# A change to a kernel

A Trainium2 kernel in Tile. Each change is traced through the code before it is run; then its result is given, and at the end why.

## The inputs

From the reference program:

~~~python
kernel_name = 'mk_perceiver_d1_seqx_r2_a373e8'
~~~

The reference program's inputs, by name, type and shape:

~~~text
x: float32 [8, 64, 512]
ctx_1024: float32 [8, 1601, 512]
mask_BxS2_if0: int32 [8, 1601]
L0_xattn_Wk: float32 [512, 512]
L0_xattn_bk: float32 [512]
L0_xattn_Wv: float32 [512, 512]
L0_xattn_bv: float32 [512]
L0_xattn_Wq: float32 [512, 512]
L0_xattn_bq: float32 [512]
L0_xattn_Woff: float32 [80, 512]
L0_xattn_boff: float32 [80]
L0_xattn_Wo: float32 [512, 512]
L0_xattn_bo: float32 [512]
L0_attn_log_A: float32 [512]
L0_attn_W_B: float32 [512, 512]
L0_attn_b_B: float32 [512]
L0_attn_W_C: float32 [512, 512]
L0_attn_b_C: float32 [512]
L0_attn_W_D: float32 [512, 512]
L0_attn_b_D: float32 [512]
L0_attn_log_dt: float32 [1]
L0_ffn_router_weight: float32 [16, 512]
L0_ffn_router_bias: float32 [16]
L0_ffn_w_gate: float32 [16, 256, 512]
L0_ffn_w_up: float32 [16, 256, 512]
L0_ffn_w_down: float32 [16, 512, 256]
~~~

## The kernel

This version passes the check below. Parts that the changes do not touch are left out, as marked.

~~~python
import math
from contextlib import ExitStack, contextmanager
import ml_dtypes
import numpy as np
import concourse.bass as bass
import concourse.bacc as bacc
import concourse.tile as tile
from concourse import mybir
from concourse.bass_utils import run_bass_kernel_spmd
from concourse.masks import make_identity
from concourse._compat import with_exitstack
F32 = mybir.dt.float32
F32R = mybir.dt.float32r
BF16 = mybir.dt.bfloat16
F16 = mybir.dt.float16
I32 = mybir.dt.int32
U32 = mybir.dt.uint32
AF = mybir.ActivationFunctionType
ALU = mybir.AluOpType
AX = mybir.AxisListType
PSUM = bass.MemoryType.PSUM
P = 128
B, Q, D = 8, 64, 512
T = B * Q
H, HD, NK = 16, 32, 5
S = 1601
NC = D // P
NT = T // P
HT = T // 2
E, I = 16, 256
LO_POS, HI_POS = 96, 1569
NQ = NK * Q
BLOCKS = [3, 3, 3, 2, 2, 2] + [1] * 4 + [0] * 6
ORDER = [0, 6, 1, 7, 2, 8, 3, 9, 4, 5]
UNITS = [r for r in ORDER for _ in range(BLOCKS[r])]
NU = len(UNITS)
FEW = [10, 11, 12, 13]
CAP = 32
VP = 5
WAT = 7
ROWS = "AAPAPAPA", "APAPADDA"
KVAT = [0, 1, 2, 3, 5, 7]
PS = 3, 2
FEWAT = [3, 6, 10, 13]
NM = NU + len(FEW)
NOVER = 15
MAGIC = 12582912.0
NBLK = 13
class Work:
    def __init__(self, nc):
        self.nc = nc
    def split(self, hi, lo, src, lo_eng=None, hi_eng=None):
        nc = self.nc
        if hi_eng is None:
            self.hi = nc.scalar.copy(hi, src)
        else:
            self.hi = hi_eng.tensor_copy(hi, src)
        return (lo_eng or nc.vector).tensor_tensor(lo, src, hi, ALU.subtract)
    def mm3(self, out, lh, rh, steps, more_follow=False):
        n = len(steps)
        for i, k in enumerate(steps):
            lhi, llo = lh(k)
            rhi, rlo = rh(k)
            last = i == n - 1 and not more_follow
            self.nc.tensor.matmul(out, lhi, rlo, start=(i == 0), stop=False)
            self.nc.tensor.matmul(out, lhi, rhi, start=False, stop=False)
            mm = self.nc.tensor.matmul(out, llo, rhi, start=False, stop=last)
        return mm
def layernorms(nc, pool, xs, outs, tag, centred=None):
    V = nc.vector
    n = len(xs)
    mv = pool.tile([P, n, 2], F32, name=f"bmv{tag}", tag=f"bmv{n}")
    for i, x in enumerate(xs):
        st = pool.tile([P, 6], F32, name=f"bst{tag}{i}", tag="bst")
        V.bn_stats(st, x)
        V.bn_aggr(mv[:, i], st)
    if centred:
        for i, x in enumerate(xs):
            V.tensor_scalar(outs[i], x, mv[:, i, 0:1], None, ALU.subtract)
            centred(i, outs[i])
    ve = pool.tile([P, n], F32, name=f"ve{tag}", tag=f"ve{n}")
    V.tensor_scalar(ve, mv[:, :, 1], 1e-5, None, ALU.add)
    xh = pool.tile([P, n], F32, name=f"xh{tag}", tag=f"xh{n}")
    V.tensor_scalar(xh, ve, -0.5, None, ALU.mult)
    sh = pool.tile([P, n], I32, name=f"sh{tag}", tag=f"sh{n}")
    V.tensor_scalar(sh, ve.bitcast(I32), 1, None, ALU.arith_shift_right)
    y = pool.tile([P, n], F32, name=f"y{tag}", tag=f"y{n}")
    V.tensor_scalar(y.bitcast(I32), sh, -1.0, 1597463007.0, ALU.mult, ALU.add)
    t = pool.tile([P, n], F32, name=f"t{tag}", tag=f"t{n}")
    for _ in range(3):
        if n == 1:
            V.scalar_tensor_tensor(t, y, y, xh, ALU.mult, ALU.mult)
        else:
            V.tensor_tensor(t, y, y, ALU.mult)
            V.tensor_tensor(t, t, xh, ALU.mult)
        V.scalar_tensor_tensor(y, t, 1.5, y, ALU.add, ALU.mult)
    if not centred:
        for i, x in enumerate(xs):
            last = V.tensor_scalar(outs[i], x, mv[:, i, 0:1], y[:, i:i + 1], ALU.subtract, ALU.mult)
        return last
    return y
@with_exitstack
def tile_perceiver(ctx: ExitStack, tc: tile.TileContext, a, out, dbg=None):
    nc = tc.nc
    wk = Work(nc)
    dbg = dbg or {}
    V = nc.vector
    const = ctx.enter_context(tc.tile_pool(name="const", bufs=1))
    ident = const.tile([P, P], F32, name="ident")
    make_identity(nc, ident)
    xv = a["x"].rearrange("(t p) d -> p t d", p=P)
    cones = const.tile([P, 120], F32, name="cones")
    V.memset(cones, 1.0)
    farflag = const.tile([1, 1], I32, name="farflag")
    small = ctx.enter_context(tc.tile_pool(name="small", bufs=4))
    dram = ctx.enter_context(tc.tile_pool(name="dram", bufs=1, space=bass.MemoryType.DRAM))
    xn2d = dram.tile([T, D], F32, name="xn2d")
    ixd = dram.tile([NT, 2, 80, Q], F32, name="ixd")
    pools = {}
    def psum(stack, w, n):
        if w:
            pools["w"] = stack.enter_context(tc.tile_pool(name="psW", bufs=w, space=PSUM))
        pools["n"] = stack.enter_context(tc.tile_pool(name="psN", bufs=n, space=PSUM))
    def wide(nm):
        return pools["w"].tile([P, 1024], F32, name=nm, tag="w")
    def narrow(nm):
        return pools["n"].tile([P, 512], F32, name=nm, tag="n")
    def after(first, second):
        tc.add_manual_dep(second.ins, first.ins.name, mybir.DependencyInfo(
            mybir.DependencyClass.NoSync, mybir.DependencyReason.DATA), reason="order")
    @contextmanager
    def in_order(*engines):
        bb = nc.cur_bb.bb
        n = len(bb.instructions)
        yield
        prev = {}
        for i in bb.instructions[n:]:
            if i.engine in engines:
                if i.engine in prev:
                    tc.add_manual_dep(i, prev[i.engine], mybir.DependencyInfo(
                        mybir.DependencyClass.NoSync, mybir.DependencyReason.DATA), reason="order")
                prev[i.engine] = i.name
    def transposed(xn, hi, lo, tt, nm):
        ps = narrow(f"tr{nm}")
        for c in range(NC):
            nc.tensor.transpose(ps[:, c * P:(c + 1) * P], xn[:, c * P:(c + 1) * P], ident)
        v = ps.rearrange("p (c t) -> p c t", c=NC)
        return wk.split(hi[:, :, tt * P:(tt + 1) * P], lo[:, :, tt * P:(tt + 1) * P], v)
    def route_constants():
        c = {}
        for nm, sh, dtp in (("rbR", [P, E], F32), ("c_iota", [P, P], F32), ("c_tri", [P, 2, P], BF16),
                            ("c_jlt", [P, 4, 4], F32), ("c_ntok", [P, NT], F32), ("c_tok", [P, NT], F32),
                            ("c_idx", [P, P], F16), ("c_shift", [CAP, 4, P], BF16), ("c_few", [E, P], BF16),
                            ("c_rev", [1, E], BF16), ("c_c16", [P, P], BF16), ("c_rk", [E, 2, P], BF16),
                            ("c_ecol", [E, 1], BF16)):
            c[nm] = rt.tile(sh, dtp, name=nm)
            nc.sync.dma_start(c[nm], a[nm])
        return c
    rt = ctx.enter_context(tc.tile_pool(name="rt", bufs=1))
    pools["r"] = rt
    lg = rt.tile([P, NT, E], F32, name="lg")
    NK4 = NT * 4
    def r_(shape, nm, dtp=F32):
        return pools["r"].tile([P] + shape, dtp, name=nm, tag=nm)
    def route_half(h, rs, before=None):
        if h == 0:
            rs.update(rows=[], sc=r_([NT, E], "scs"), ch=r_([NT, 4, 4], "ch"), oh=r_([NT, 4, E], "oh", BF16),
                      msk=r_([NT, E], "msk", BF16), jblk=r_([NT, E], "jblk"), rank=r_([NT, E], "rank", BF16),
                      posk=r_([NT, 4], "posk"), R=r_([NK4, P], "R", F16))
        sc, ch, oh, msk, jblk, rank, posk = (rs[k] for k in ("sc", "ch", "oh", "msk", "jblk", "rank", "posk"))
        iot, tri = rs["c_iota"], rs["c_tri"]
        n2 = slice(2 * h, 2 * h + 2)
        def f_(shape, nm, dtp=F32):
            return rt.tile([P] + shape, dtp, name=f"{nm}{h}", tag=f"{nm}{h}")
        nc.scalar.activation(sc[:, n2], lg[:, n2], AF.Sigmoid)
        V.tensor_tensor(ch[:, n2].rearrange("p t g i -> p t (g i)"), sc[:, n2],
                        rs["rbR"][:, None, :].to_broadcast([P, 2, E]), ALU.add)
        chg = ch[:, n2].rearrange("p t g i -> p (t g) i")
        mx2 = f_([8, 2], "mx2")
        s3 = f_([8, 3], "s3")
        V.tensor_tensor(mx2, chg[:, :, 0:4:2], chg[:, :, 1:4:2], ALU.max)
        V.tensor_tensor(s3[:, :, 0:2], chg[:, :, 0:4:2], chg[:, :, 1:4:2], ALU.add)
        V.tensor_tensor(s3[:, :, 2:3], mx2[:, :, 0:1], mx2[:, :, 1:2], ALU.add)
        gs = f_([2, 4], "gs")
        V.tensor_reduce(gs.rearrange("p t g -> p (t g)"), s3, axis=AX.X, op=ALU.max)
        sh = [P, 2, 4, 4]
        gi = gs[:, :, :, None].to_broadcast(sh)
        gj = gs[:, :, None, :].to_broadcast(sh)
        c1 = f_([2, 4, 4], "c1")
        c2 = f_([2, 4, 4], "c2")
        V.tensor_tensor(c2, gj, gi, ALU.is_equal)
        V.tensor_tensor(c1, gj, gi, ALU.is_gt)
        V.tensor_tensor(c2, c2, rs["c_jlt"][:, None].to_broadcast(sh), ALU.mult)
        V.tensor_tensor(c1, c1, c2, ALU.add)
        rk = f_([8], "rk")
        V.tensor_reduce(rk, c1.rearrange("p t i j -> p (t i) j"), axis=AX.X, op=ALU.add)
        V.tensor_scalar(rk, rk, 2.0, -1.0e9, ALU.is_ge, ALU.mult)
        V.tensor_tensor(chg, chg, rk[:, :, None].to_broadcast([P, 8, 4]), ALU.add)
        m8 = f_([2, 8], "m8")
        i8 = f_([2, 8], "i8", U32)
        for t in range(2):
            V.max_with_indices(m8[:, t], i8[:, t], ch[:, 2 * h + t].rearrange("p g i -> p (g i)"))
        idf = f_([2, 4], "idf")
        V.tensor_copy(idf, i8[:, :, 0:4])
        sh = [P, 8, E]
        V.tensor_tensor(oh[:, n2].rearrange("p t k e -> p (t k) e"), iot[:, None, 0:E].to_broadcast(sh),
                        idf.rearrange("p t k -> p (t k)")[:, :, None].to_broadcast(sh), ALU.is_equal)
        with nc.allow_low_precision(reason="sums of four numbers 0 or 1 with at most one 1"):
            V.tensor_reduce(msk[:, n2], oh[:, n2].rearrange("p t k e -> p t e k"), axis=AX.X, op=ALU.add)
        pr = narrow(f"rank{h}")
        for t in range(2 * h, 2 * h + 2):
            o_ = pr[:, (t % 2) * E:(t % 2 + 1) * E]
            mm = nc.tensor.matmul(o_, tri[:, 0], msk[:, t], start=True, stop=(t == 0))
            if before:
                after(before, mm)
            for s_ in range(t):
                nc.tensor.matmul(o_, tri[:, 1], msk[:, s_], start=False, stop=(s_ == t - 1))
        rs[f"pr{h}"] = pr
    def route_places(h, rs):
        oh, jblk, rank, posk, R = (rs[k] for k in ("oh", "jblk", "rank", "posk", "R"))
        n2 = slice(2 * h, 2 * h + 2)
        prv = rs[f"pr{h}"][:, :2 * E].rearrange("p (t e) -> p t e", t=2)
        V.tensor_scalar(jblk[:, n2], prv, 1.0 / 128.0, -63.5 / 128.0, ALU.mult, ALU.add)
        V.tensor_scalar(jblk[:, n2], jblk[:, n2], MAGIC, -MAGIC, ALU.add, ALU.add)
        V.scalar_tensor_tensor(rank[:, n2], jblk[:, n2], -128.0, prv, ALU.mult, ALU.add)
        tmp = rt.tile([P, 2, 4, E], BF16, name=f"tmp{h}", tag=f"tmp{h}")
        V.tensor_tensor(tmp, oh[:, n2], rank[:, n2, None, :].to_broadcast([P, 2, 4, E]), ALU.mult)
        V.tensor_reduce(posk[:, n2], tmp, axis=AX.X, op=ALU.add)
        npk = rt.tile([P, 2, 4], F32, name=f"npk{h}", tag=f"npk{h}")
        V.tensor_scalar(npk, posk[:, n2], -1.0, None, ALU.mult)
        for i in range(8):
            t, k = 2 * h + i // 4, i % 4
            if ROWS[h][i] == "A":
                far = rt.tile([P, P], F16, name=f"far{h}{i}", tag=f"far{i % 2}")
                nc.scalar.activation(far, rs["c_idx"], AF.Abs, bias=npk[:, i // 4, k:k + 1])
                rs["act"] = nc.scalar.activation(R[:, 4 * t + k], far, AF.Relu, bias=rs["c_tok"][:, t:t + 1],
                                                 scale=rs["c_ntok"][:, t:t + 1])
            else:
                def row(eng, o, p_, t):
                    return eng.tensor_scalar(o, rs["c_idx"], p_, rs["c_tok"][:, t:t + 1], ALU.is_equal, ALU.mult)
                args = R[:, 4 * t + k], posk[:, t, k:k + 1], t
                if ROWS[h][i] == "D":
                    rs["rows"].append(lambda a=args: row(V, *a))
                else:
                    row(nc.gpsimd, *args)
    def route_order(rs):
        msk, iot, tri = (rs[k] for k in ("msk", "c_iota", "c_tri"))
        pk = wide("key")
        one = tri[0:1, 1]
        for t in range(NT):
            nc.tensor.matmul(pk[:, :E], rs["c_c16"], msk[:, t], start=(t == 0), stop=False)
        nc.tensor.matmul(pk[:, :E], one, rs["c_rev"], start=False, stop=True)
        for t in range(NT):
            nc.tensor.matmul(pk[:E, E:E + 1], msk[:, t], rs["c_c16"][:, 0:1], start=(t == 0), stop=False)
        nc.tensor.matmul(pk[:E, E:E + 1], rs["c_rev"], one[:, 0:1], start=False, stop=True)
        key = rt.tile([E, E + 1], F32, name="key", tag="key")
        V.tensor_copy(key, pk[:E, :E + 1])
        GT = rt.tile([E, E], BF16, name="GT", tag="GT")
        V.tensor_scalar(GT, key[:, :E], key[:, E:E + 1], None, ALU.is_lt)
        po = wide("order")
        nc.tensor.matmul(po[:E, :E], tri[:E, 1, :E], GT, start=True, stop=True)
        nc.tensor.matmul(po[:E, E:E + 1], GT, tri[:E, 1, 0:1], start=True, stop=True)
        OT = rt.tile([E, E], BF16, name="OT", tag="OT")
        V.tensor_scalar(OT, po[:E, :E], rs["c_tok"][:E, 0:1], -1.0, ALU.subtract, ALU.is_equal)
        OF = rt.tile([E, E], BF16, name="OF", tag="OF")
        V.scalar_tensor_tensor(OF, key[:, :E], 16.0 * (CAP + 1), OT, ALU.is_lt, ALU.mult)
        rc = rt.tile([E, 1], F32, name="rc", tag="rc")
        V.tensor_copy(rc, po[:E, E:E + 1])
        Oc = rt.tile([E, E], BF16, name="Oc", tag="Oc")
        V.tensor_scalar(Oc, iot[:E, :E], rc, None, ALU.is_equal)
        pb = narrow("tb")
        nc.tensor.matmul(pb[:, E:2 * E], rs["c_rk"][:, 1], OT, start=True, stop=True)
        nc.tensor.matmul(pb[:, :E], rs["c_rk"][:, 0], OT, start=True, stop=False)
        nc.tensor.matmul(pb[:, :E], rs["c_few"], OF, start=False, stop=True)
        nc.tensor.matmul(pb[0:1, 2 * E:3 * E], rs["c_ecol"], Oc, start=True, stop=True)
        eri = rt.tile([1, E], I32, name="eri", tag="eri")
        rs["copy"] = V.tensor_copy(eri, pb[0:1, 2 * E:3 * E])
        rs.update(pb=pb, eri=eri, pk=pk)
    def chosen(rs, un, n, nm):
        tmp = r_([NT, 4, E], "tmp", BF16)
        unk = r_([NK4], "unk")
        V.tensor_tensor(tmp, rs["oh"], un[:, :, None, :].to_broadcast([P, NT, 4, E]), ALU.mult)
        V.tensor_reduce(unk, tmp.rearrange("p t k e -> p (t k) e"), axis=AX.X, op=ALU.add)
        UO = r_([NK4, n], f"UO{nm}", F16)
        sh = [P, NK4, n]
        V.tensor_tensor(UO, rs["c_idx"][:, None, 1:n + 1].to_broadcast(sh), unk[:, :, None].to_broadcast(sh),
                        ALU.is_equal)
        return UO
    def slot_tokens(rs, UO, n):
        pt = narrow("slots")
        for i in range(NK4):
            nc.tensor.matmul(pt[:, :n], rs["R"][:, i], UO[:, i], start=(i == 0), stop=(i == NK4 - 1))
        return pt
    def slot_weights(rs, UO, n, nm, before=None, behind=None):
        sh = [P, NK4, n]
        VW = r_([NK4, 3, n], f"VW{nm}", BF16)
        for i in range(3):
            vw = V.tensor_tensor(VW[:, :, i], UO, rs["wp"][:, i, :, None].to_broadcast(sh), ALU.mult)
            if behind:
                after(behind, vw)
        pw = narrow(f"slotw{nm}")
        for i in range(NK4):
            mm = nc.tensor.matmul(pw[:, :3 * n], rs["R1"][:, i], VW[:, i].rearrange("p v u -> p (v u)"),
                                  start=(i == 0), stop=(i == NK4 - 1))
            if i == 0 and before:
                after(before, mm)
        s3 = r_([3, n], f"s3{nm}")
        V.tensor_copy(s3.rearrange("p v u -> p (v u)"), pw[:, :3 * n])
        return s3
    def summed(s3, sw):
        V.tensor_tensor(sw, s3[:, 0], s3[:, 1], ALU.add)
        V.tensor_tensor(sw, sw, s3[:, 2], ALU.add)
    def scatter_places(tok, sidx, emp):
        V.tensor_scalar(emp, tok, 0.5, 4096.0, ALU.is_lt, ALU.mult)
        return V.scalar_tensor_tensor(sidx, tok, -1.0, emp, ALU.add, ALU.add)
    def route_units(rs):
        pb, jblk = rs["pb"], rs["jblk"]
        tbp = pb[:, :2 * E].rearrange("p (i e) -> p i e", i=2)
        un, inm = r_([NT, E], "un", BF16), r_([NT, E], "inm", BF16)
        shE = [P, NT, E]
        first = [V.tensor_tensor(inm, jblk, tbp[:, 0, None, :].to_broadcast(shE), ALU.is_lt),
                 V.tensor_tensor(un, jblk, tbp[:, 1, None, :].to_broadcast(shE), ALU.add),
                 V.tensor_tensor(un, un, inm, ALU.mult)]
        for op, row in zip(first[1:], rs["rows"]):
            after(op, row())
        UO = chosen(rs, un, NM, "m")
        pt = slot_tokens(rs, UO, NM)
        gidx = r_([NU + 1], "gidx", I32)
        last = V.tensor_scalar(gidx[:, :NU], pt[:, :NU], -1.0, 0.0, ALU.add, ALU.max)
        tok = r_([NM], "tok")
        after(last, V.tensor_copy(tok, pt[:, :NM]))
        tb, cnt = r_([2, E], "tb"), r_([E], "cnt")
        after(last, V.tensor_copy(tb, tbp))
        after(last, V.tensor_copy(cnt, rs["pk"][:, :E]))
        rs.update(cnt=cnt, gidx=gidx, UO=UO, tok=tok, tb=tb, last=last)
    def route_weights(rs, early, behind, before):
        oh, sc, UO, R, tok = (rs[k] for k in ("oh", "sc", "UO", "R", "tok"))
        sidx, sw = rs["sidx"], rs["sw"]
        scatter_places(tok[:, :NU], sidx[:, :NU], r_([NU], "emp"))
        R1 = r_([NK4, P], "R1", BF16)
        after(early, V.tensor_scalar(R1, R, 1.0, None, ALU.min))
        tmp = r_([NT, 4, E], "tmpw")
        after(early, V.tensor_tensor(tmp, oh, sc[:, :, None, :].to_broadcast([P, NT, 4, E]), ALU.mult))
        wts = r_([NT, 4], "wts")
        wtf = wts.rearrange("p t k -> p (t k)")
        V.tensor_reduce(wtf, tmp.rearrange("p t k e -> p (t k) e"), axis=AX.X, op=ALU.add)
        wsum = r_([NT], "wsum")
        V.tensor_reduce(wsum, wts, axis=AX.X, op=ALU.add)
        V.tensor_scalar(wsum, wsum, 1e-20, None, ALU.add)
        V.reciprocal(wsum, wsum)
        V.tensor_tensor(wts, wts, wsum[:, :, None].to_broadcast([P, NT, 4]), ALU.mult)
        V.tensor_scalar(wts, wts, 2.5, None, ALU.mult)
        wp = r_([3, NK4], "wp", BF16)
        w1 = r_([NK4], "w1")
        V.tensor_copy(wp[:, 0], wtf)
        V.tensor_tensor(w1, wtf, wp[:, 0], ALU.subtract)
        V.tensor_copy(wp[:, 1], w1)
        V.tensor_tensor(wp[:, 2], w1, wp[:, 1], ALU.subtract)
        rs.update(wp=wp, R1=R1)
        s3 = slot_weights(rs, UO, NM, "m", before, behind)
        summed(s3[:, :, :NU], sw[:, :NU])
        rs["s3"] = s3
    def route_few(rs):
        tok, gidx, sidx, sw, s3 = (rs[k] for k in ("tok", "gidx", "sidx", "sw", "s3"))
        nf = len(FEW)
        few = rt.tile([CAP, 5, nf], BF16, name="few", tag="few")
        hund = rt.tile([CAP, nf], F32, name="hund", tag="hund")
        tf = tok[:CAP, NU:NM]
        V.tensor_scalar(hund, tf, 1.0 / 16.0, -0.46875, ALU.mult, ALU.add)
        V.tensor_scalar(hund, hund, MAGIC, -MAGIC, ALU.add, ALU.add)
        V.tensor_scalar(few[:, 0], hund, 16.0, None, ALU.mult)
        V.scalar_tensor_tensor(few[:, 1], hund, -16.0, tf, ALU.mult, ALU.add)
        V.tensor_copy(few[:, 2:], s3[:CAP, :, NU:NM])
        pf = narrow("few")
        for g in range(nf):
            nc.tensor.matmul(pf[:, :5], rs["c_shift"][:, g], few[:, :, g], start=(g == 0), stop=(g == nf - 1))
        f5 = r_([5], "f5")
        V.tensor_copy(f5, pf[:, :5])
        tfew = r_([1], "tfew")
        V.tensor_tensor(tfew, f5[:, 0:1], f5[:, 1:2], ALU.add)
        V.tensor_scalar(gidx[:, NU:], tfew, -1.0, 0.0, ALU.add, ALU.max)
        scatter_places(tfew, sidx[:, NU:], r_([1], "empf"))
        summed(f5[:, 2:, None], sw[:, NU:])
        blk = r_([E], "blk")
        V.tensor_scalar(blk, rs["cnt"], 1.0 / 2048.0, 0.49245, ALU.mult, ALU.add)
        V.tensor_scalar(blk, blk, MAGIC, -MAGIC, ALU.add, ALU.add)
        over = r_([E], "over")
        V.tensor_tensor(over, blk, rs["tb"][:, 0], ALU.subtract)
        V.tensor_scalar(over, over, 0.0, None, ALU.max)
        oend = r_([E], "oend")
        V.tensor_tensor_scan(oend, rs["c_tri"][:, 1, :E], over, 0.0, ALU.mult, ALU.add)
        nov = rt.tile([1, 1], I32, name="nov", tag="nov")
        V.tensor_copy(nov, oend[0:1, E - 1:E])
        rs.update(over=over, oend=oend, nov=nov)
    def route_beyond(rs):
        jblk, tb, over, oend, iot = (rs[k] for k in ("jblk", "tb", "over", "oend", "c_iota"))
        ob = r_([E], "ob")
        V.tensor_tensor(ob, oend, over, ALU.subtract)
        V.scalar_tensor_tensor(ob, ob, 1.0, tb[:, 0], ALU.add, ALU.subtract)
        un, inm = r_([NT, E], "un", BF16), r_([NT, E], "inm", BF16)
        shE = [P, NT, E]
        V.tensor_tensor(inm, jblk, tb[:, 0, None, :].to_broadcast(shE), ALU.is_ge)
        V.tensor_tensor(un, jblk, ob[:, None, :].to_broadcast(shE), ALU.add)
        V.tensor_tensor(un, un, inm, ALU.mult)
        UO = chosen(rs, un, NOVER, "o")
        tok = r_([NOVER], "toko")
        V.tensor_copy(tok, slot_tokens(rs, UO, NOVER)[:, :NOVER])
        gidx, sidx, emp, sw = (r_([NOVER], f"{n}o", d) for n, d in (("gidx", I32), ("sidx", I32), ("emp", F32),
                                                                    ("sw", F32)))
        V.tensor_scalar(gidx, tok, -1.0, 0.0, ALU.add, ALU.max)
        scatter_places(tok, sidx, emp)
        summed(slot_weights(rs, UO, NOVER, "o"), sw)
        ex1 = r_([NOVER, E], "ex1")
        V.tensor_tensor(ex1, oend[:, None, :].to_broadcast([P, NOVER, E]),
                        iot[:, 0:NOVER, None].to_broadcast([P, NOVER, E]), ALU.is_le)
        exf = r_([NOVER], "exf")
        V.tensor_reduce(exf, ex1, axis=AX.X, op=ALU.add)
        exi = r_([NOVER], "exi", I32)
        V.tensor_scalar(exi, exf, 15.0, None, ALU.min)
        return gidx, sidx, sw, exi
    def layers(general, rs):
        xs = ExitStack()
        psum(xs, *PS)
        xp = xs.enter_context(tc.tile_pool(name="xp", bufs=1))
        w8 = xs.enter_context(tc.tile_pool(name="w8", bufs=2))
        rawp = xs.enter_context(tc.tile_pool(name="rawp", bufs=2))
        def load_raw(nm, shape, pieces=2, behind=None):
            raw = rawp.tile(shape, F32, name=f"{nm}r", tag="raw")
            n = shape[1] // pieces
            for i in range(pieces):
                cs = slice(i * n, (i + 1) * n)
                ld = nc.sync.dma_start(raw[:, cs], a[nm][:, cs])
                if behind:
                    after(behind, ld)
            return raw
        def split_raw(nm, raw, pool, tag=None, engs=(nc.gpsimd, nc.gpsimd), behind=None):
            shape = list(raw.shape)
            hi = pool.tile(shape, F32R, name=f"{nm}h", tag=f"{tag or nm + 'h'}")
            lo = pool.tile(shape, F32R, name=f"{nm}l", tag=f"{tag or nm + 'l'}")
            n = shape[1] // len(engs)
            for i, eng in enumerate(engs):
                cs = slice(i * n, (i + 1) * n)
                wk.split(hi[:, cs], lo[:, cs], raw[:, cs], lo_eng=eng)
                if behind:
                    after(behind, wk.hi)
            return hi, lo
        def load(nm, shape, pool, dtp=F32):
            t_ = pool.tile(shape, dtp, name=nm)
            nc.sync.dma_start(t_, a[nm])
            return t_
        ap_ = xs.enter_context(tc.tile_pool(name="ap", bufs=4 if general else 6))
        kvp = xs.enter_context(tc.tile_pool(name="kvp", bufs=4))
        crp = xs.enter_context(tc.tile_pool(name="crp", bufs=2))
        x1 = xp.tile([P, NT, D], F32, name="x1")
        qT = xp.tile([P, NC, T], F32, name="qT")
        flags = xp.tile([80, 2], F32, name="flags")
        kv, ctxs, wts, st = {}, {}, {}, {}
        def load_rows(b, src=None):
            cr = crp.tile([P, NC, P], F32, name=f"cr{b}", tag="cr")
            nc.sync.dma_start(cr, a["ctxw"][b] if src is None else src)
            kv[b] = kvp.tile([P, 2, D], F32, name=f"kv{b}", tag="kv")
            return cr
        def load_ctx(b, cr=None, lo_eng=nc.gpsimd):
            cr = cr or load_rows(b)
            chl = crp.tile([P, 2, NC, P], F32R, name=f"chl{b}", tag="chl")
            wk.split(chl[:, 0], chl[:, 1], cr, lo_eng=lo_eng)
            ctxs[b] = chl
        def project_kv(b, j, psum=narrow, cs=range(NC)):
            chl = ctxs[b]
            wh, wl = wts["kv"[j]]
            if cs[0] == 0:
                st["kv", b, j] = psum(f"kvp{b}{j}")[:, :D]
            ps = st["kv", b, j]
            for c in cs:
                nc.tensor.matmul(ps, chl[:, 0, c], wl[:, c], start=(c == 0), stop=False)
                nc.tensor.matmul(ps, chl[:, 0, c], wh[:, c], start=False, stop=False)
                nc.tensor.matmul(ps, chl[:, 1, c], wh[:, c], start=False, stop=(c == NC - 1))
            if cs[-1] == NC - 1:
                V.tensor_tensor(kv[b][:, j], ps, bkv[:, j], ALU.add)
        with ExitStack() as es:
            ep = es.enter_context(tc.tile_pool(name="ep", bufs=1))
            ip = es.enter_context(tc.tile_pool(name="ip", bufs=2))
            for t in range(2):
                nc.sync.dma_start(x1[:, t, :], xv[:, t, :])
            crs = {}
            if not general:
                crs[0] = load_rows(0)
            wkr = rawp.tile([P, NC, D], F32, name="WkTr", tag="raw")
            for c in range(2):
                nc.sync.dma_start(wkr[:, c], a["WkT"][:, c])
            wqr = load_raw("WqT", [P, NC, D], 4)
            for c in range(2, 4):
                nc.sync.dma_start(wkr[:, c], a["WkT"][:, c])
            bkv = xp.tile([P, 2, D], F32, name="bkv", tag="bkv")
            nc.sync.dma_start(bkv[:, 0], a["bkv"][:, 0])
            for t in range(2, 4):
                nc.sync.dma_start(x1[:, t, :], xv[:, t, :])
            bq = load("bqT", [P, NC], ep)
            mk = load("maskT", [P, 13, B], ep, I32)
            boff = load("boff", [80, 2], ep)
            woffr = load("WoffT", [P, NC, 80], ep)
            loc = load("c_loc", [80, Q], ep)
            if not general:
                crs[1] = load_rows(1)
            npos = load("c_npos", [P, 1], xp)
            nc.sync.dma_start(bkv[:, 1], a["bkv"][:, 1])
            Lf = ep.tile([80, B, Q], F32, name="Lf")
            Lif = ep.tile([80, B, Q], F32, name="Lif")
            def two_parts(nm):
                return [ap_.tile([P, NC, HT], F32R, name=f"{nm}{x}", tag="A") for x in "hl"]
            def lengths():
                mf = ep.tile([P, 13, B], F32, name="mf")
                V.tensor_scalar(mf, mk, -1.0, 1.0, ALU.mult, ALU.add)
                ml = ep.tile([P, B], F32, name="ml")
                V.tensor_reduce(ml, mf.rearrange("p j b -> p b j"), axis=AX.X, op=ALU.add)
                lps = narrow("lps")
                nc.tensor.matmul(lps[:80, :B], cones[:, :80], ml, start=True, stop=True)
                L = ep.tile([80, B], F32, name="L")
                V.tensor_scalar(L, lps[:80, :B], -1.0, None, ALU.add)
                V.tensor_copy(Lf, L[:, :, None].to_broadcast([80, B, Q]))
                Li = ep.tile([80, B], F32, name="Li")
                V.reciprocal(Li, L)
                V.tensor_copy(Lif, Li[:, :, None].to_broadcast([80, B, Q]))
            xn, xnhl = {}, {}
            def q_norm(h):
                for tt in range(2):
                    xn[h, tt] = ip.tile([P, D], F32, name=f"xn{2 * h + tt}", tag=f"xn{tt}")
                    layernorms(nc, small, [x1[:, 2 * h + tt, :]], [xn[h, tt]], f"a{2 * h + tt}")
            def q_turn(h):
                xnhl[h] = two_parts(f"xn{h}")
                for tt in range(2):
                    transposed(xn[h, tt], *xnhl[h], tt, f"a{2 * h + tt}")
                st["xh"] = wk.hi
# ... lines 534 to 552 left out
            def places(h, qTh, qTl):
# ... lines 554 to 556 left out
                ix = ap_.tile([P, 20 * Q], F32, name=f"ix{h}", tag="A")
# ... lines 558 to 579 left out
            def k0(cs):
                if general:
                    return
                if cs[0] == 0:
                    st["k0"] = wide("kvp00")[:, :D]
                for c in cs:
                    nc.tensor.matmul(st["k0"], crs[0][:, c], wkr[:, c], start=(c == 0), stop=(c == NC - 1))
                if cs[-1] == NC - 1:
                    V.tensor_tensor(kv[0][:, 0], st["k0"], bkv[:, 0], ALU.add)
# ... lines 589 to 620 left out
        vp = xs.enter_context(tc.tile_pool(name="vp", bufs=VP))
        qp = xs.enter_context(tc.tile_pool(name="qp", bufs=2))
        lp = xs.enter_context(tc.tile_pool(name="lp", bufs=1))
        wself = load_raw("c_wsel", [P, 8, P], 1)
        wsel = lp.tile([P, 8, P], F32R, name="wsel")
# ... lines 626 to 628 left out
        def row_weights(t, q4, minus_pos):
            A = []
            for bb in range(2):
                A.append(ap_.tile([P, 20, Q], F32, name=f"A{t}{q4}{bb}", tag="A"))
                Af = A[bb].rearrange("p i q -> p (i q)")
                src = ixd[t, bb, q4 * 20:(q4 + 1) * 20].rearrange("(o k) q -> o (k q)", o=1)
                st["ld", t * 4 + q4] = nc.sync.dma_start(Af, src.to_broadcast([P, 20 * Q]))
                nc.scalar.activation(Af, Af, AF.Abs, bias=minus_pos)
                V.tensor_scalar(Af, Af, -1.0, 0.0, ALU.add, ALU.min)
            return A
        def sample(t, q4, j, A):
            ps = wide(f"s{t}{q4}{j}").rearrange("p (b n) -> p b n", b=2)[:, :, :NQ]
            for bb in range(2):
                for hh in range(4):
                    col = (q4 * 4 + hh) * HD
                    nc.tensor.matmul(ps[hh * 32:(hh + 1) * 32, bb],
                                     kv[2 * t + bb][:, j, col:col + HD],
                                     A[bb][:, hh * 5:(hh + 1) * 5], start=True, stop=True,
                                     tile_position=(0, hh * 32))
            return ps
        def product(t, q4, pk):
            pr = qp.tile([P, 2, NQ], F32, name=f"pr{t}{q4}", tag="pr")
            qv = qT[:, q4, t * P:(t + 1) * P].rearrange("p (b q) -> p b q", b=2)
            V.tensor_tensor(pr.rearrange("p b (k q) -> p b k q", k=NK),
                            pk.rearrange("p b (k q) -> p b k q", k=NK),
                            qv[:, :, None, :].to_broadcast([P, 2, NK, Q]), ALU.mult)
            return pr
        def score(q4, prs, scp):
            for qq, pr in ((q4 - 1, prs[0]), (q4, prs[1])):
                for bb in range(2):
                    g = bb * 2 + qq % 2
                    nc.tensor.matmul(scp[g * 32:(g + 1) * 32, :NQ],
                                     ssel[:, 28 - 4 * (qq // 2):60 - 4 * (qq // 2)], pr[:, bb],
                                     start=(qq < 2), stop=(qq >= 2), tile_position=(0, g * 32))
        def softmax(t, scp):
            sv = scp[:, :NQ].rearrange("p (k q) -> p k q", k=NK)
            mn = small.tile([P, Q], F32, name=f"mn{t}", tag="mn")
            V.tensor_reduce(mn, sv.rearrange("p k q -> p q k"), axis=AX.X,
                            op=ALU.min)
            ex = qp.tile([P, NK, Q], F32, name=f"ex{t}", tag="ex")
            V.tensor_tensor(ex, sv, mn[:, None, :].to_broadcast([P, NK, Q]), ALU.subtract)
            nc.scalar.activation(ex, ex, AF.Exp, scale=-0.5 / math.sqrt(HD))
            sm = small.tile([P, Q], F32, name=f"sm{t}", tag="sm")
            V.tensor_reduce(sm, ex.rearrange("p k q -> p q k"), axis=AX.X, op=ALU.add)
            rc = small.tile([P, Q], F32, name=f"rc{t}", tag="rc")
# ... lines 674 to 676 left out
            ah = qp.tile([P, NQ], F32R, name=f"ah{t}", tag="ah", bufs=1)
            al_ = qp.tile([P, NQ], F32R, name=f"al{t}", tag="al", bufs=1)
            wk.split(ah, al_, ex.rearrange("p k q -> p (k q)"))
            return ah, al_
        def weigh(t, q4, at, svq, cT):
# ... lines 682 to 686 left out
            pm = qp.tile([P, 2, NQ], F32, name=f"pm{t}{q4}", tag="pm")
# ... lines 688 to 694 left out
        def new_cT(t):
            return lp.tile([P, NC, P], F32, name=f"cT{t}", tag="cT")
        def output(t, cT):
            cTh = lp.tile([P, NC, P], F32R, name=f"cTh{t}", tag="cTh")
            cTl = lp.tile([P, NC, P], F32R, name=f"cTl{t}", tag="cTl")
            wk.split(cTh, cTl, cT)
            po = narrow(f"wo{t}")
            last = wk.mm3(po, lambda c: (cTh[:, c, :], cTl[:, c, :]),
                          lambda c: (wo[0][:, c, :], wo[1][:, c, :]), range(NC))
            V.tensor_tensor(x1[:, t, :], po, x1[:, t, :], ALU.add)
            return last
# ... lines 706 to 708 left out
        bsum = xp.tile([P, D], F32, name="bsum")
        dt = xp.tile([P, 1], F32, name="dt")
        def ss_constants():
            nc.scalar.activation(dt, scol[:, 8:9], AF.Exp)
            abar = small.tile([P, NC], F32, name="abar", tag="abar")
# ... lines 714 to 716 left out
            am = st["am"] = xp.tile([P, NC, HT], F32, name="am", tag="bkv")
# ... lines 718 to 721 left out
            bd = crp.tile([P, D], F32, name="bd", tag="cr")
# ... lines 723 to 725 left out
        def ss_weights(i):
# ... lines 727 to 732 left out
            else:
                ssw["c"] = [], []
                for i in range(2):
                    for p_ in ssw["c"]:
                        p_.append(ap_.tile([P, 2, D], F32R, name=f"WC{i}{'hl'[p_ is ssw['c'][1]]}", tag="A"))
                    wk.split(ssw["c"][0][i], ssw["c"][1][i], ssw["raw"][:, 2 * i:2 * i + 2],
                             lo_eng=(nc.gpsimd, V)[i])
        def ss_in(t):
            h, tt = divmod(t, 2)
            if tt == 0:
                st[h] = [kvp.tile([P, NC, HT], F32R, name=f"sx{p_}{h}", tag="kv") for p_ in "hl"]
            xn = crp.tile([P, D], F32, name=f"sxn{t}", tag="cr")
            st["sxn", t] = layernorms(nc, small, [x1[:, t, :]], [xn], f"s{t}")
            transposed(xn, *st[h], tt, f"s{t}")
            nc.gpsimd.tensor_tensor(x1[:, t, :], x1[:, t, :], bsum, ALU.add)
        def ss_state(h, c2):
            if c2 == 0:
                st[h] += [crp.tile([P, NC, HT], F32, name=f"{n}{h}", tag="chl") for n in ("bu", "xsc")]
                xs_ = rawp.tile([P, 2, NC, HT], F32R, name=f"xs{h}", tag="raw")
# ... lines 752 to 780 left out
        def ss_add(t, behind=None):
            add = V.tensor_tensor(x1[:, t, :], x1[:, t, :], st["y", t], ALU.add)
            if behind:
                after(behind, add)
        def ff_in(t):
            nc.sync.dma_start(out[t * P:(t + 1) * P, :], x1[:, t, :])
            xc = crp.tile([P, D], F32, name=f"fxc{t}", tag="cr")
            def turn(i, xc):
                pt = narrow(f"ftr{t}")
                for c in range(NC):
                    nc.tensor.transpose(pt[:, c * P:(c + 1) * P], xc[:, c * P:(c + 1) * P], ident)
                fT = st["f", t] = qp.tile([P, NC, P], F32, name=f"fT{t}", tag="pr")
                cp = nc.scalar.copy(fT.rearrange("p c t -> p (c t)"), pt)
                if t == 3:
                    after(cp, st["fxn", 2])
            rstd = st["rstd", t] = layernorms(nc, small, [x1[:, t, :]], [xc], f"f{t}", turn)
            xn = qp.tile([P, D], F32, name=f"fxn{t}", tag="pm")
            st["fxn", t] = nc.scalar.activation(xn, xc, AF.Copy, scale=rstd)
            nc.sync.dma_start(xn2d[t * P:(t + 1) * P, :], xn)
        def logits(t):
            pl = st["y", t][:, :E]
            for c in range(NC):
                mm = nc.tensor.matmul(pl, st["f", t][:, c], wr[:, c], start=(c == 0), stop=(c == NC - 1))
            V.tensor_scalar(lg[:, t], pl, st["rstd", t], None, ALU.mult)
            return mm
        if not general:
            steps = [(t, q4) for t in range(NT) for q4 in range(4)]
            n = len(steps)
            A = {0: row_weights(0, 0, npos), 1: row_weights(0, 1, npos)}
            svs, prs, scps, att, cTs = {}, {}, {}, {}, {}
            early, more = {}, {}
            def at(d, i, f, *args):
                d.setdefault(i, []).append(lambda: f(*args))
# ... lines 814 to 825 left out
            for i in range(n + 5):
                if i + 2 < n:
                    A[i + 2] = row_weights(*steps[i + 2], npos)
                if i < n:
# ... lines 830 to 835 left out
                    svs[i] = vp.tile([P, 2, NQ], F32, name=f"svq{t}{q4}", tag="svq")
# ... lines 837 to 861 left out
        else:
            for t in range(NT):
                acc = lp.tile([P, 2, 4, 2, NQ], F32, name=f"acc{t}", tag="acc")
                V.memset(acc, 0.0)
                with tc.For_i(0, NBLK, 1) as i:
                    far = qp.tile([P, 1], F32, name=f"far{t}", tag="far")
                    nc.sync.dma_start(far, a["c_pos"][bass.ds(i, 1)].rearrange("o p w -> p (o w)"))
                    for b in (2 * t, 2 * t + 1):
                        load_ctx(b, load_rows(b, a["ctxg"][b, bass.ds(i, 1)].rearrange("o p c t -> p (o c) t")))
                        for j in range(2):
                            project_kv(b, j)
                    for q4 in range(4):
                        A = row_weights(t, q4, far)
# ... lines 875 to 897 left out
        if not general:
            fm = small.tile([80, 1], F32, name="flagm", tag="flagm")
# ... lines 900 to 935 left out
    def experts(general, rs):
# ... lines 937 to 939 left out
        pools["r"] = ms.enter_context(tc.tile_pool(name="rm", bufs=1))
        er2 = rt.tile([1, E], I32, name="er2", tag="er2")
        erf = [rt.tile([1, 1], I32, name=f"erf{g}", tag=f"erf{g}") for g in range(4)]
        rs.update(sidx=r_([NU + 1], "sidx", I32), sw=r_([NU + 1], "sw"))
        mr = ms.enter_context(tc.tile_pool(name="mr", bufs=2))
        mg = ms.enter_context(tc.tile_pool(name="mg", bufs=2))
        mx = ms.enter_context(tc.tile_pool(name="mx", bufs=3))
        mq = ms.enter_context(tc.tile_pool(name="mq", bufs=1))
        NW = (NC + 2) * D
        first_idx = rs["eri"][0:1, 0:1]
        class Weights:
            def __init__(self, nm, idx):
                self.nm, self.idx, self.adds = f"{nm}{g_}", idx, []
            def source(self, idx=None):
                e = nc.values_load(self.idx if idx is None else idx, engines=[mybir.EngineType.SP], min_val=0, max_val=15,
                                   skip_runtime_bounds_check_because="an expert's number")
                return a["moe"][bass.ds(e, 1)].rearrange("o p w -> p (o w)")
            def load(self):
                src = self.source()
                self.raw = []
                for p_ in range(3):
                    if p_ == 2 and self.idx is first_idx:
                        er1 = rt.tile([1, 1], I32, name="er1", tag="er1")
                        after(rs["last"], V.tensor_copy(er1, first_idx))
                        src = self.source(er1[0:1, 0:1])
                    r = mr.tile([P, 1024], F32, name=f"mr{self.nm}{p_}", tag=f"mr{p_}")
                    nc.sync.dma_start(r, src[:, p_ * 1024:(p_ + 1) * 1024])
                    self.raw.append(r)
            def split(self, part, behind=None):
                if part == 0:
                    self.hi, self.lo = ([mg.tile([P, 1024], F32R, name=f"m{x}{self.nm}{p_}", tag=f"m{x}{p_}")
                                         for p_ in range(3)] for x in "hl")
                for cs in (slice(0, D), slice(D, 2 * D)):
                    s_ = wk.split(self.hi[part][:, cs], self.lo[part][:, cs], self.raw[part][:, cs])
                    if behind:
                        after(behind, wk.hi)
                    if self.idx is first_idx:
                        after(rs["last"], s_)
                if self.idx is first_idx:
                    if part == 0:
                        after(s_, V.tensor_copy(er2, rs["eri"]))
            def part(self, k):
                cs = slice(k % 2 * D, (k % 2 + 1) * D)
                return self.hi[k // 2][:, cs], self.lo[k // 2][:, cs]
        class Whole(Weights):
            def load(self):
                src = self.source()
                self.raw = mq.tile([P, NW], F32, name=f"mq{self.nm}", tag=f"mq{self.nm}")
                for p_ in range(3):
                    cs = slice(p_ * 1024, (p_ + 1) * 1024)
                    nc.sync.dma_start(self.raw[:, cs], src[:, cs])
        class Unit:
            def __init__(self, nm, w, gidx, sidx, sw):
                self.nm, self.w, self.gidx, self.sidx, self.sw = f"{nm}{g_}", w, gidx, sidx, sw
            def gather(self):
                self.xg = mx.tile([P, D], F32, name=f"xg{self.nm}", tag="xg", bufs=5)
                nc.gpsimd.indirect_dma_start(
                    out=self.xg, out_offset=None, in_=xn2d,
                    in_offset=bass.IndirectOffsetOnAxis(ap=self.gidx, axis=0))
            def rows(self):
                self.xh = mx.tile([P, NC, P], F32R, name=f"mxh{self.nm}", tag="mxh")
                self.xl = mx.tile([P, NC, P], F32R, name=f"mxl{self.nm}", tag="mxl")
                self.xr = transposed(self.xg, self.xh, self.xl, 0, f"m{self.nm}")
            def gate_up(self, half):
                w = self.w
                if half == 0:
                    self.pg = narrow(f"pg{self.nm}")
                for c in (2 * half, 2 * half + 1):
                    gh, gl = w.part(c)
                    nc.tensor.matmul(self.pg, self.xh[:, c], gl, start=(c == 0), stop=False)
                    nc.tensor.matmul(self.pg, self.xh[:, c], gh, start=False, stop=False)
                    self.gu = nc.tensor.matmul(self.pg, self.xl[:, c], gh, start=False, stop=(c == NC - 1))
            def act(self):
                self.hs = mx.tile([P, I], F32, name=f"hs{self.nm}", tag="hs")
                self.silu = nc.scalar.activation(self.hs, self.pg[:, :I], AF.Silu)
                self.hu = V.tensor_tensor(self.hs, self.hs, self.pg[:, I:], ALU.mult)
            def turned(self):
                ph = narrow(f"ph{self.nm}")
                for c in range(2):
                    nc.tensor.transpose(ph[:, c * P:(c + 1) * P], self.hs[:, c * P:(c + 1) * P], ident)
                return ph[:, :I]
            def turn(self):
                self.hh = mx.tile([P, I], F32R, name=f"hh{self.nm}", tag="hh")
                self.hl = mx.tile([P, I], F32R, name=f"hl{self.nm}", tag="hl")
                wk.split(self.hh, self.hl, self.turned())
            def down(self):
                w = self.w
                self.py = narrow(f"py{self.nm}")
                wk.mm3(self.py, lambda c: (self.hh[:, c * P:(c + 1) * P], self.hl[:, c * P:(c + 1) * P]),
                       lambda c: w.part(NC + c), range(2))
            def store(self):
                y = mx.tile([P, D], F32, name=f"y{self.nm}", tag="y")
                nc.scalar.activation(y, self.py, AF.Copy, scale=self.sw)
                add = nc.gpsimd.indirect_dma_start(
                    out=out, out_offset=bass.IndirectOffsetOnAxis(ap=self.sidx, axis=0),
                    in_=y, in_offset=None, compute_op=ALU.add, bounds_check=T - 1, oob_is_err=False)
                adds = self.w.adds if isinstance(self.w, Weights) else []
                for other in adds:
                    tc.declare_no_dep(add.ins, other, reason="different rows")
                adds.append(add.ins)
        class Shared(Unit):
            def quads(self, ps, lhs, k0, kn):
                for k in kn:
                    for g in range(4):
                        gs = slice(g * CAP, (g + 1) * CAP)
                        nc.tensor.matmul(ps[gs, :], lhs[:, k - k0, gs], self.w[g].raw[:, k * D:(k + 1) * D],
                                         start=(k == k0), stop=(k == k0 + lhs.shape[1] - 1),
                                         tile_position=(0, g * CAP))
            def rows(self):
                ps = narrow(f"tr{self.nm}")
                for c in range(NC):
                    nc.tensor.transpose(ps[:, c * P:(c + 1) * P], self.xg[:, c * P:(c + 1) * P], ident)
                self.xT = mx.tile([P, NC, P], F32, name=f"mxT{self.nm}", tag="mxh")
                nc.scalar.copy(self.xT.rearrange("p c t -> p (c t)"), ps)
            def gate_up(self, half):
                if half == 0:
                    self.pg = narrow(f"pg{self.nm}")
                self.quads(self.pg, self.xT, 0, (2 * half, 2 * half + 1))
            def turn(self):
                self.hT = mx.tile([P, 2, P], F32, name=f"mhT{self.nm}", tag="hh")
                nc.scalar.copy(self.hT.rearrange("p c t -> p (c t)"), self.turned())
            def down(self):
                self.py = narrow(f"py{self.nm}")
                self.quads(self.py, self.hT, NC, (NC, NC + 1))
        def run_units(U, hooks={}):
            n = len(U)
            ws, first = [], {}
            for i, un in enumerate(U):
                if isinstance(un.w, Weights) and un.w not in ws:
                    first[i] = len(ws)
                    ws.append(un.w)
            def do(i, f, *args):
                if 0 <= i < n:
                    getattr(U[i], f)(*args)
            def wdo(i, f, *args):
                if i in first:
                    getattr(ws[first[i]], f)(*args)
            def wload(k):
                if k < len(ws):
                    ws[k].load()
            LEAD = 1
            wload(LEAD - 1)
            for i in range(-5, n + 3):
# ... lines 1083 to 1088 left out
                do(i, "gate_up", 1)
                do(i + 2, "rows")
                do(i - 1, "down")
                do(i - 2, "store")
                for p_ in range(3):
                    wdo(i + 2, "split", p_, U[i - 1].silu if 0 < i <= n and p_ == 2 else None)
                if i + 2 in first:
                    wload(first[i + 2] + LEAD)
        after(rs["act"], nc.scalar.activation(rt.tile([1, 1], F32, name="silu", tag="silu"), cones[0:1, 0:1], AF.Silu))
        gidx, sidx, sw = rs["gidx"], rs["sidx"], rs["sw"]
        rw = {r: Weights(f"r{r}", first_idx if r == 0 else er2[0:1, r:r + 1]) for r in ORDER}
        fw = [Whole(f"f{g}", erf[g][0:1, 0:1]) for g, r in enumerate(FEW)]
        def at(u):
            return gidx[:, u:u + 1], sidx[:, u:u + 1], sw[:, u:u + 1]
        units = [Unit(u, rw[r], *at(u)) for u, r in enumerate(UNITS)]
        units.insert(NU - 1, Shared("f", fw, *at(NU)))
        def load_few(g):
            def f(u):
                after(u.hu, V.tensor_copy(erf[g], rs["eri"][0:1, FEW[g]:FEW[g] + 1]))
                fw[g].load()
            return f
        hooks = {i: load_few(g) for g, i in enumerate(FEWAT)}
        hooks[2] = lambda u: route_weights(rs, units[1].xr, units[0].hu, u.gu)
        hooks[4] = lambda u: route_few(rs)
        with in_order(mybir.EngineType.PE):
            run_units(units, hooks)
        def over_units(by, x0, x1_):
            gi, si, sw_, exi = by
            run_units([Unit(f"x{x}", Weights(f"x{x}", exi[0:1, x:x + 1]), gi[:, x:x + 1], si[:, x:x + 1],
                            sw_[:, x:x + 1]) for x in range(x0, x1_)])
# ... lines 1119 to 1130 left out
        ms.close()
        pools["r"] = rt
    state = {}
    layers(False, state)
# ... lines 1135 to 1140 left out
def layout(x, ctx_1024, mask_BxS2_if0, **w):
# ... lines 1142 to 1144 left out
    def lhs(m):
        n, k = m.shape
        return np.ascontiguousarray(m.T.reshape(k // P, P, n).transpose(1, 0, 2))
    def percol(v):
        return np.ascontiguousarray(v.reshape(-1, P).T)
# ... lines 1150 to 1206 left out
    d["c_c16"] = np.full((P, P), 16.0, f).astype(bf16)
    first = [1 + (UNITS + FEW).index(r) if r in UNITS + FEW else 0 for r in range(E)]
    rk = np.stack([np.array(BLOCKS, f), np.array(first, f)], axis=1)
    d["c_rk"] = np.ascontiguousarray(np.broadcast_to(rk[:, :, None], (E, 2, P))).astype(bf16)
    d["c_ecol"] = np.arange(E, dtype=f)[:, None].astype(bf16)
# ... lines 1212 to 1226 left out
def kernel(**inputs):
    arrays = layout(**inputs)
    nc = bacc.Bacc("TRN2", target_bir_lowering=False, num_devices=1)
    aps = {n: nc.dram_tensor(n, v.shape, mybir.dt.from_np(v.dtype), kind="ExternalInput").ap()
           for n, v in arrays.items()}
    out = nc.dram_tensor("out", (T, D), F32, kind="ExternalOutput").ap()
    with tile.TileContext(nc, schedule_with_timeline_sim=True) as tc:
        tile_perceiver(tc, aps, out)
    r = run_bass_kernel_spmd(nc, [arrays], core_ids=[0])
    return np.asarray(r.results[0]["out"]).reshape(B, Q, D)
~~~

## The check

Each version is built for the chip and then run in the instruction-level simulator with its race detector on. The run must end, and the outputs must be finite and agree with the reference within bounds. A version can fail by a data race, a semaphore race, a deadlock, NaN or inf, wrong values, a read of memory that it has not written, or a refusal by the build. The simulator fills memory that was never written with NaN and refuses most reads of bytes that still belong to an earlier tile. Tile gives a tile its slot at its first write; tiles of one tag take their slots in the order in which the code first writes them, while other ready work may be reordered; a deadlock over slots is found when the kernel is built. The race detector takes semaphore waits and drains, with what follows from them, as order. Queue order serves between TensorE's matmuls and transposes, except in the row-tile case below; on another engine it does not order a compute instruction's write after an earlier compute instruction's read, whatever the distance. It also counts as data races, when nothing orders them, two engines on one PSUM bank and 32-partition quadrant, reads included; two matmuls from different row tiles of one tiling mode into one bank and quadrant; and two Pool instructions in which different Q7 cores both read or both write the same 16 partitions, the cores being counted from each operand's start partition. A wait on an engine's compute instruction covers its earlier compute instructions. Most reads of SBUF or PSUM bytes last written under another tensor's name are refused, padding included.

## Change 1, to the kernel above

~~~diff
--- before.py
+++ after.py
@@ -38,7 +38,7 @@
 CAP = 32
 VP = 5
 WAT = 7
-ROWS = "AAPAPAPA", "APAPADDA"
+ROWS = "AAPAPAPA", "APAPADDD"
 KVAT = [0, 1, 2, 3, 5, 7]
 PS = 3, 2
 FEWAT = [3, 6, 10, 13]
@@ -231,7 +231,7 @@
         for i in range(8):
             t, k = 2 * h + i // 4, i % 4
             if ROWS[h][i] == "A":
-                far = rt.tile([P, P], F16, name=f"far{h}{i}", tag=f"far{i % 2}")
+                far = rt.tile([P, P], F16, name=f"far{h}{i}", tag=f"far{ROWS[h][:i].count('A') % 2}")
                 nc.scalar.activation(far, rs["c_idx"], AF.Abs, bias=npk[:, i // 4, k:k + 1])
                 rs["act"] = nc.scalar.activation(R[:, 4 * t + k], far, AF.Relu, bias=rs["c_tok"][:, t:t + 1],
                                                  scale=rs["c_ntok"][:, t:t + 1])
@@ -321,8 +321,8 @@
         first = [V.tensor_tensor(inm, jblk, tbp[:, 0, None, :].to_broadcast(shE), ALU.is_lt),
                  V.tensor_tensor(un, jblk, tbp[:, 1, None, :].to_broadcast(shE), ALU.add),
                  V.tensor_tensor(un, un, inm, ALU.mult)]
-        for op, row in zip(first[1:], rs["rows"]):
-            after(op, row())
+        for i, row in enumerate(rs["rows"]):
+            after(first[min(i + 1, 2)], row())
         UO = chosen(rs, un, NM, "m")
         pt = slot_tokens(rs, UO, NM)
         gidx = r_([NU + 1], "gidx", I32)
~~~

### Trace

1. The diff.
 - ROWS[1] goes from "APAPADDA" to "APAPADDD". Only h=1, i=7 changes, so t=3, k=3 and column R[:, 15].
 - The tag of the F16 [P, P] tile `far` goes from `i % 2` to the parity of the number of "A" letters before i (pool rt, bufs=1).
 - In `route_units` the `zip(first[1:], rs["rows"])` becomes an enumeration, with `first[min(i + 1, 2)]` as the instruction that goes before.

2. Is column 15 still written, and once only? In `route_places(1, rs)` the letters give A for i=0, 2, 4 (columns 8, 10, 12), P for i=1, 3 (9, 11), and D for i=5, 6, 7 (13, 14, 15). For i=7 the args are `R[:, 15], posk[:, 3, 3:4], 3`. The lambda binds `a=args` as a default, so it does not pick up a later args. `row` is a free name, but each redefinition has the same body. The list is fresh through `rs.update(rows=[], ...)` at h=0, so a second routing pass does not inherit entries.

3. Do all three lambdas run? The old zip pairs first[1:] (two items) with the rows and would have dropped a third, leaving R[:, 15] unwritten. The new loop gives i=0 → first[1], i=1 → first[2], i=2 → first[min(3, 2)] = first[2]. `first` has three elements, so the index is legal, and `row()` is called three times. The loop closes this suspicion.

4. Is the write before the read? The first reader printed is `slot_tokens`, with `nc.tensor.matmul(pt[:, :n], rs["R"][:, i], UO[:, i], ...)`, i up to NK4 - 1 = 15. The call stands after the row loop, so Tile sees the DVE write first and adds the wait. R1 in `route_weights` reads all of R later still. The other column writers (ACT, Pool) touch disjoint bytes of R.

5. Is the instruction legal on VectorE? `tensor_scalar(R, c_idx, posk col, c_tok col, ALU.is_equal, ALU.mult)` has one SBUF tensor input, F16, and two [P, 1] scalars. The Trainium skill's VectorE page requires two such scalars to share a dtype; posk is F32 by the default of `r_` and c_tok is declared F32. All operands start at partition 0. Since there is one tensor input, the two-SBUF-input hang condition cannot begin here.

6. Does the value agree? The ACT pair gives Relu(c_tok + c_ntok·|idx − posk|). At distance 0 it is c_tok. The DVE row gives c_tok where idx equals posk and 0 elsewhere, the same formula that Pool rows use in the same matrix. c_ntok's contents are in layout, partly left out, but the DVE row does not read it. Hence column 15 has the same meaning as columns 13 and 14. The write is to the same F16 tile.

7. Is posk ready? `posk[:, n2]` is written by tensor_reduce for h=1 before the loop, t=3 lies in slice(2, 4), and the DVE row reads it afterwards. The read is from the persistent `posk` tile, not the `tmp1` buffer. A same-engine read after write still needs a semaphore, which Tile emits from the tracked access.

8. Far tags, by hand. h=0, "AAPAPAPA": A at i=0, 1, 3, 5, 7 with prior counts 0, 1, 2, 3, 4, so far0, far1, far0, far1, far0. h=1: i=0, 2, 4 with counts 0, 1, 2, so far0, far1, far0. Both tags existed before with the same [P, P] F16 size, so there is no space growth. The f-string has single quotes inside double quotes and the colon inside brackets, so it parses.

9. Could a slot cycle arise? Each far is written by Abs and read only by the Relu right after it in the code. far03 needs far00's Relu, which depends on far00's Abs and constants; far10 needs far07's Relu. The dependencies of these far tiles only point backwards, and the write-after-read on one slot is tracked by Tile. No cycle follows.

10. Does the moved `rs["act"]` matter? It is now the Relu of i=4, h=1 instead of i=7. The printed user is `after(rs["act"], nc.scalar.activation(... AF.Silu))`, a NoSync ordering edge on ACT. No data passes through it, and an earlier instruction cannot close a cycle. npk1[:, 1, 3] is merely no longer read.

11. Do the new `after` edges form a cycle? first[2] depends on first[0], first[1] and pb, none of which reads R. Both rows after first[2] are DVE instructions with later edges only to slot_tokens. `last` reads pt after the matmuls. The graph stays acyclic.

12. Weighing. No fault was found. The riskiest new access is the read of R[:, 15] by the sixteenth slot matmul; it is closed by the enumeration over all of `rs["rows"]`, which emits the third row before `slot_tokens`. The forecast is a pass.

Verdict before the run: it passes the check (chance of passing: 96 in 100).

### Result

The version passed the check.

## Why change 1 passed

A near version read memory that it had not written, or went out of bounds:

~~~text
RuntimeError: Attempt to read data for sbuf tensor R_2182 (id: 347) accessed memory that's uninitialized
~~~

From that version to this one:

~~~diff
--- before.py
+++ after.py
@@ -322,6 +322,6 @@
                  V.tensor_tensor(un, jblk, tbp[:, 1, None, :].to_broadcast(shE), ALU.add),
                  V.tensor_tensor(un, un, inm, ALU.mult)]
-        for op, row in zip(first[1:], rs["rows"]):
-            after(op, row())
+        for i, row in enumerate(rs["rows"]):
+            after(first[min(i + 1, 2)], row())
         UO = chosen(rs, un, NM, "m")
         pt = slot_tokens(rs, UO, NM)
~~~

The change makes `ROWS[1]` end in three D's, so three lambdas enter `rs["rows"]`, writing columns 13, 14 and 15 of `R`. Nothing else writes those columns in that pass. `slot_tokens` then runs matmuls over all NK4 = 16 columns of `rs["R"]`, so every lambda must have been called by then.

The version could most easily have broken in `route_units`. `first[1:]` holds two items, so the near version's `zip(first[1:], rs["rows"])` stops after two rows and never calls the third. Column 15 then has no writer, and the simulator reports `sbuf tensor R_2182` as "uninitialized". The message does not name the reader; the slot matmul with i = 15 is the likely one, the first printed read of that column.

The passing version iterates `enumerate(rs["rows"])` and clamps the predecessor to `first[min(i + 1, 2)]`: rows 0, 1, 2 follow `first[1]`, `first[2]`, `first[2]`. All three writes are issued before `slot_tokens`. The deciding rule, that `zip` ends with its shorter argument and that the simulator refuses most reads of unwritten memory, this matmul's among them, comes from the code and the message. In the kernel before the change there were two D's for two items, so `zip` dropped nothing.

On a chip. No chip run of this version is shown, and a pass in the simulator leaves that open.

The trace in hindsight. The forecast was right. Step 3 decided it: it counted two items in `first[1:]` against three rows, saw that the old `zip` would leave `R[:, 15]` unwritten, and closed the doubt with the clamped index. The near version's message confirms that count. The recounts of columns in step 2 and of the far tags in step 8 hold. One step is too narrow: step 11 gives the rows later edges only to `slot_tokens`, though `R1` in `route_weights` also reads all of `R`, as step 4 says; that read comes later still, so no cycle follows and its conclusion stands. Step 6 rested partly on the unprinted contents of `c_ntok`; the pass settles for the simulator that the DVE row gives acceptable values, and also the absence of the slot cycle asked about in step 9 and of the cycle of order edges asked about in step 11.

To carry over. When a list of deferred writes grows, count it against whatever it is zipped with: `zip` silently drops the surplus, and the tile those writes should fill is then read unwritten.
